# A change to a kernel

A Trainium2 kernel in raw Bass for eight cores. Each change is traced through the code before it is run; then its result is given, and at the end why.

## The inputs

From the reference program:

~~~python
kernel_name = 'mk_seq_postln_d1_jaxref_r8_28b925'
_drawn_inputs = setup_inputs
def setup_inputs(seed: int=0):
    np.random.seed(seed)
    _w = jnp.asarray
    def _L0_attn_setup():
        import math
        import jax, jax.numpy as jnp
        import numpy as np
        B, T, C, H = (8, 128, 128, 16)
        HD = C // H
        key = jax.random.key(seed)
        ks = jax.random.split(key, 7)
        return {'x': jax.random.normal(ks[0], (B, T, C), dtype=jnp.float32), 'Wattn': jax.random.normal(ks[1], (C, 3 * C), dtype=jnp.float32) * 0.02, 'battn': jax.random.normal(ks[2], (3 * C,), dtype=jnp.float32) * 0.02, 'Wproj': jax.random.normal(ks[3], (C, C), dtype=jnp.float32) * 0.02, 'bproj': jax.random.normal(ks[4], (C,), dtype=jnp.float32) * 0.02, 'embk': jax.random.normal(ks[5], (T, HD), dtype=jnp.float32) * 0.02, 'embv': jax.random.normal(ks[6], (T, HD), dtype=jnp.float32) * 0.02}
    _L0_attn_in = _L0_attn_setup()
    def _L0_ffn_setup():
        import jax, jax.numpy as jnp
        import numpy as np
        B, S, H, I, E_ROUTED, TOP_K = (8, 256, 128, 256, 8, 2)
        def _expert(x, Wg, Wu, Wd):
            return jax.nn.silu(x @ Wg.T) * (x @ Wu.T) @ Wd.T
        key = jax.random.key(seed)
        ks = jax.random.split(key, 9)
        s = 0.02
        return {'x': jax.random.normal(ks[0], (B, S, H), dtype=jnp.float32), 'Wg_s': jax.random.normal(ks[1], (I, H), dtype=jnp.float32) * s, 'Wu_s': jax.random.normal(ks[2], (I, H), dtype=jnp.float32) * s, 'Wd_s': jax.random.normal(ks[3], (H, I), dtype=jnp.float32) * s, 'Wg': jax.random.normal(ks[4], (E_ROUTED, I, H), dtype=jnp.float32) * s, 'Wu': jax.random.normal(ks[5], (E_ROUTED, I, H), dtype=jnp.float32) * s, 'Wd': jax.random.normal(ks[6], (E_ROUTED, H, I), dtype=jnp.float32) * s, 'Wr': jax.random.normal(ks[7], (E_ROUTED, H), dtype=jnp.float32) * s, 'rb': jnp.zeros((E_ROUTED,), dtype=jnp.float32)}
    _L0_ffn_in = _L0_ffn_setup()
    _d = {'L0_attn_x': _L0_attn_in['x'], 'L0_attn_Wattn': _L0_attn_in['Wattn'], 'L0_attn_battn': _L0_attn_in['battn'], 'L0_attn_Wproj': _L0_attn_in['Wproj'], 'L0_attn_bproj': _L0_attn_in['bproj'], 'L0_attn_embk': _L0_attn_in['embk'], 'L0_attn_embv': _L0_attn_in['embv'], 'L0_ffn_Wg_s': _L0_ffn_in['Wg_s'], 'L0_ffn_Wu_s': _L0_ffn_in['Wu_s'], 'L0_ffn_Wd_s': _L0_ffn_in['Wd_s'], 'L0_ffn_Wg': _L0_ffn_in['Wg'], 'L0_ffn_Wu': _L0_ffn_in['Wu'], 'L0_ffn_Wd': _L0_ffn_in['Wd'], 'L0_ffn_Wr': _L0_ffn_in['Wr'], 'L0_ffn_rb': _L0_ffn_in['rb']}
    _x0 = _d['L0_attn_x']
    _d['L0_attn_x'] = jax.random.normal(jax.random.fold_in(jax.random.key(seed), 1), (16, 256, 128), dtype=_x0.dtype)
    del _x0
    return _d
def setup_inputs(seed=0):
    import zlib
    import numpy as np
    out = dict(_drawn_inputs(seed))
    spreads = {'L0_ffn_rb': (0.0, 0.8)}
    factors = {'L0_attn_Wattn': 7.242,
     'L0_attn_battn': 8.0,
     'L0_attn_Wproj': 6.179,
     'L0_attn_bproj': 2.747,
     'L0_attn_embk': 8.0,
     'L0_attn_embv': 8.0,
     'L0_ffn_Wg_s': 6.703,
     'L0_ffn_Wu_s': 6.509,
     'L0_ffn_Wd_s': 6.449,
     'L0_ffn_Wg': 8.0,
     'L0_ffn_Wu': 8.0,
     'L0_ffn_Wd': 8.0,
     'L0_ffn_Wr': 8.0}
    for name, (base, spread) in spreads.items():
        noise = np.random.default_rng([zlib.crc32(name.encode()), seed]).standard_normal(out[name].shape)
        drawn = base * np.exp(spread * noise) if base else spread * noise
        out[name] = jnp.asarray(drawn.astype(out[name].dtype))
    for name, factor in factors.items():
        out[name] = (out[name] * factor).astype(out[name].dtype)
    return out
~~~

## The kernel

This version passes the check below. Parts that the changes do not touch are left out, as marked.

~~~python
from contextlib import ExitStack
import concourse.bass as bass
from concourse import mybir
ALU = mybir.AluOpType
ACT = mybir.ActivationFunctionType
AX = mybir.AxisListType
F32 = mybir.dt.float32
F16 = mybir.dt.float16
BF16 = mybir.dt.bfloat16
I32 = mybir.dt.int32
CORES = 8
P = 128
EPS = 1e-5
H = 16
class LayerNorm:
    STEPS = 10
    ROOT_BITS = float(0x5f3759df - (1 << 22))
    def __init__(self, sb, name, rows):
        self.rows = rows
        self.stats = sb(name + "_stats", [P, rows, 6], F32)
        self.mean_var = sb(name + "_mean_var", [P, rows, 2], F32)
        work = sb(name + "_work", [P, 4, rows], F32)
        self.half, self.root, self.prod, self.square = (work[:, i, :] for i in range(4))
    def before(self, step):
        made = [self.rows, self.rows, 1, 1, 1, 1, 1, 2, 2, 1]
        return sum(made[:step])
    def count(self):
        return self.before(self.STEPS)
# ... lines 29 to 61 left out
def layer_norm_apply(nc, dve, root_ready, value, dst, src, w, done):
    dve.wait_ge(root_ready, value)
    for i in range(w.rows):
        nc.vector.tensor_scalar(dst[:, i, :], src[:, i, :], w.mean_var[:, i, 0:1], w.root[:, i:i + 1], ALU.subtract,
                                ALU.mult).then_inc(done, 1)
def attention_and_experts(nc, x, first, Wkv, xT1, bv, Wp, bp, ekrows, evrows, Wup, Wdn, WrT, rb,
                          ident_in, masks_in, quad_mask_in, seld_in, causal_in, tri_in, out):
    B, T, C = x.shape
    D = C // H
    REL = T - P
    G = T // 8
    PAIRS = G // 2
    SCALE = 1.0 / float(D) ** 0.5
    QUADS = H // 4
    E1, I = Wup.shape[2], Wup.shape[3]
    E = E1 - 1
    TILES = B * T // P
    CH = T // P
    TOK = T
    UNITS = 2 * E1
    SUMS = E1 * CH
    RANK = 5
    LAG, KEPT = 4, 10
    HELD = 5
    FLUSH = 1
    assert B == 2 and C == P and T == 2 * P and D == 8 and I == 2 * P
    ctx = ExitStack()
    with ctx:
        def sem(name):
            return ctx.enter_context(nc.semaphore(name))
        def sb(name, shape, dt):
            return ctx.enter_context(nc.sbuf_tensor(name, shape, dt))
# ... lines 94 to 97 left out
        wdnh = sb("wdnh", [P, E1, 2, C], F16)
        wdnl = sb("wdnl", [P, E1, 2, C], F16)
# ... lines 100 to 112 left out
        ln2 = [LayerNorm(sb, f"ln2_{c}", CH) for c in range(B)]
        eps_col = sb("eps_col", [P, 1], F32)
        std = sb("std", [P, CH], F32)
# ... lines 116 to 123 left out
        weight = [sb(f"weight{c}", [P, CH, E1], F32) for c in range(B)]
# ... lines 125 to 138 left out
        ESW = T + 8
# ... lines 140 to 156 left out
        WB = [P * (g // (G // 2) + 1) for g in range(G)]
        PB = [sum(WB[:g]) for g in range(G)]
# ... lines 159 to 163 left out
        S = [ctx.enter_context(nc.psum_tensor(f"S{i}", [P, 512], F32)) for i in range(4)]
        TB = [ctx.enter_context(nc.psum_tensor(f"TB{i}", [P, 512], F32)) for i in range(3)]
        XB = ctx.enter_context(nc.psum_tensor("XB", [P, 512], F32))
        by_unit = qbd[:, :, :, :].rearrange("p a g c -> p (a g c)").bitcast(F32)
        acc = [by_unit[:, TOK * c:TOK * (c + 1)].rearrange("p (i c) -> p i c", i=CH) for c in range(0, 2)]
        res = [by_unit[:, TOK * c:TOK * (c + 1)].rearrange("p (i c) -> p i c", i=CH) for c in range(2, 4)]
        sg = [by_unit[:, TOK * i:TOK * (i + 1)] for i in range(4, 4 + HELD)]
        hid = [by_unit[:, TOK * i:TOK * (i + 1)] for i in range(4 + HELD, 4 + 2 * HELD)]
        hidh, hidl = ([quads[:, TOK * i:TOK * (i + 1)] for i in range(at, at + KEPT)] for at in (0, KEPT))
        SEL = TB + [XB]
        GU, DB = TB + S[0:2], S[2:4]
        rows = XB[:, 0:2 * C].rearrange("p (i c) -> p i c", i=2)
        LG = XB[:, T:T + TILES * E]
        qd = [nc.dram_tensor(f"qd{m}", [2, D, H, (T // 2, T)[m]], F16, kind="Internal").ap() for m in range(B)]
        qk_by_channel = [nc.dram_tensor(f"{name}_by_channel", [2, P, T], F16, kind="Internal").ap() for name in "qk"]
        y1d = [nc.dram_tensor(f"y1d{n}", [H // 4, P, T], F32, kind="Internal").ap() for n in range(B)]
        rdend = [nc.dram_tensor(f"rdend{n}", [H, T], F32, kind="Internal").ap() for n in range(B)]
        Z2_ROW = H * 2 * 4 * 8
        Y2_BLOCK = 32 * Z2_ROW + 4 * 8
        y2d = [nc.dram_tensor(f"y2d{n}", [4, Y2_BLOCK], F32, kind="Internal").ap() for n in range(B)]
        def by_channel(n):
            src = y1d[n][0, 0, 0:1]
            return bass.AP(tensor=src.tensor, offset=src.offset, ap=[[T, D], [32 * T, H], [1, T]])
        def own_windows(n, a, half):
            src = y2d[n][2 * a, 4 * 8 * half:4 * 8 * half + 1]
            return bass.AP(tensor=src.tensor, offset=src.offset, ap=[[2 * 4 * 8, D * H], [D * Z2_ROW + 8, 8], [1, 8]])
        def by_window(y):
            return y[:, :].rearrange("p (w a j) -> p a w j", a=2, j=8)
        def turned_windows(y):
            return y[:, :].rearrange("p (a w j) -> p a w j", a=2, j=8)
# ... lines 194 to 256 left out
        x1_done = sem("x1_done")
        rden_done = sem("rden_done")
        ysum_done = [sem("ysum_by_vector"), sem("ysum_by_gpsimd")]
        yT_done = [sem("yT_by_vector"), sem("yT_by_gpsimd")]
        xpb_done = sem("xpb_done")
        proj_ready = sem("proj_ready")
        xturn_ready = sem("xturn_ready")
        xh_done = sem("xh_done")
        xl_done = sem("xl_done")
        logit_ready = sem("logit_ready")
        logit_done = sem("logit_done")
        half_turned = sem("half_turned")
        gate_done = sem("gate_done")
        rank_chain = sem("rank_chain")
        ones_done = sem("ones_done")
        up_ready = sem("up_ready")
        silu_done = sem("silu_done")
        hid_done = sem("hid_done")
        hi_done = sem("hidh_done")
        lo_done = sem("hidl_done")
        down_ready = sem("down_ready")
        acc_done = sem("acc_done")
        ln2_chain = sem("ln2_chain")
        eps_ready = sem("eps_ready")
        std_done = sem("std_done")
        root_done = sem("root_done")
        lo_v = sem("hidl_by_vector")
        fin_done = sem("fin_done")
        stored = sem("stored")
        ORDER = [15, 14, 13, 12, 11, 10, 1, 0, 9, 8, 3, 2, 7, 6, 5, 4]
        assert sorted(ORDER) == list(range(PAIRS))
        def bank(o, n):
            return S[(o + 2 * n) % 4]
        GROUPS = [(28, 1), (28, 0), (24, 1), (24, 0), (20, 1), (20, 0), (0, 0), (16, 1), (16, 0), (4, 0), (12, 0),
                  (8, 0)]
        SLOT = [[4, 5, 6, 7, 8, 9, 10, 11, 12, 13, None, None], [3, 4, 5, 6, 8, 9, 10, 11, 12, 13, None, None]]
        NG = len(GROUPS)
        PT1_LAST = 7
        BY_DVE = [[2, 4, 7, 9], [1, 3, 4, 5, 7, 9, 10]]
        BY_ACT = [[i for i in range(NG) if i not in by_dve] for by_dve in BY_DVE]
        Y_ORDER = list(range(4))
        Y_ACT = Y_ORDER[0::2]
        Y_DVE = Y_ORDER[1::2]
        GP = G // 4
        PIECES = [3, 2, 0, 1]
        PIECE_AT = [0, 4, 6, 12]
        def count(g, gs):
            return sum(1 for j in gs if j <= g)
        def y_bank(i, n):
            if i < 2:
                return bank(i, n)
            return bank(2 + i % 2, n) if n else TB[i % 2]
        def y_ready_wait(eng, n, i):
            eng.wait_ge(y_ready, n * len(Y_ORDER) + Y_ORDER.index(i) + 1)
        def y_out_wait(eng, n, i):
            if i in Y_ACT:
                eng.wait_ge(y_out_a, n * len(Y_ACT) + Y_ACT.index(i) + 1)
            else:
                eng.wait_ge(y_out_v, n * len(Y_DVE) + Y_DVE.index(i) + 1)
        def group_out_wait(eng, n, g):
            done, by = (tr_out_a, BY_ACT) if g in BY_ACT[n] else (tr_out_v, BY_DVE)
            eng.wait_ge(done, sum(map(len, by[:n])) + count(g, by[n]))
        def spare_unit(n):
            return {B * E1 - 3: B * UNITS - HELD, B * E1 - 2: B * UNITS - HELD + 1}.get(n)
        def down_bank(n):
            spare = spare_unit(n)
            return DB[n % 2] if spare is None else GU[spare % HELD]
        def by_head(part, g0, groups):
            return (qbd[:, part, g0:g0 + groups, :].rearrange("p g (h t) -> p g h t", h=H),
                    qs[0][:, part, 8 * g0:8 * (g0 + groups)].rearrange("p (g t) -> p g t", t=8).unsqueeze(2)
                    .broadcast_to([P, groups, H, 8]),
                    masks[:, 0, :].rearrange("p (h t) -> p h t", h=H).unsqueeze(1).broadcast_to([P, groups, H, 8]))
        def by_token(m, p):
            return (q2[m][:, p * GP:p * GP + GP, :].rearrange("p g (h t) -> p g h t", h=H),
                    q2rep[m][:, :, 8 * p * GP:8 * (p + 1) * GP].rearrange("p h (g t) -> p g h t", t=8),
                    masks[:, 1, :].rearrange("p (h t) -> p h t", h=H).unsqueeze(1).broadcast_to([P, GP, H, 8]))
        def by_quad_head(quad):
            return (q_quad[:, quad, :, :].rearrange("p g (h t) -> p g h t", t=8),
                    q_spread[:, quad, :].rearrange("p (g t) -> p g t", t=8).unsqueeze(2).broadcast_to([P, G, 4, 8]),
                    quad_mask[:, :].rearrange("p (h t) -> p h t", t=8).unsqueeze(1).broadcast_to([P, G, 4, 8]))
        def normalise(ops, eng, n):
            eng.wait_ge(y1_back[n], 32)
            eng.wait_ge(y2_back[n], 4 * 16)
            ops.tensor_tensor(turned_windows(yT2[n]), by_window(yT1[n]), turned_windows(yT2[n]),
                              ALU.add).then_inc(ysum_done[n], 1)
            eng.wait_ge(ysum_done[n], 1)
            ops.tensor_tensor(by_window(yT1[n]), turned_windows(yT2[n]), by_window(rden[n]),
                              ALU.mult).then_inc(yT_done[n], 1)
        block = ctx.enter_context(nc.Block())
        @block.sync
        def _(sp):
            def spill_q(m):
                sp.wait_ge(qlo_done, m + 1)
                for a in range(2):
                    sp.dma_start(qd[m][a].rearrange("d h t -> h d t"),
                                 qs[m][:, a, 0:qd[m].shape[3]]).then_inc(q_spill[m], 16)
            def spread_q(m):
                sp.wait_ge(q_spill[m], 32)
                src = qd[m].rearrange("a d h t -> (a d) (h t)")
                sp.dma_start(q2rep[m][:, :, :].rearrange("p h t -> p (h t)"),
                             src.unsqueeze(1).broadcast_to([2 * D, 8, src.shape[1]])).then_inc(q2rep_in[m], 16)
            def spill_quads(i, part_done, src, spilled):
                sp.wait_ge(*part_done)
                sp.dma_start(qk_by_channel[i].rearrange("a c t -> c a t"), src[:, :, :]).then_inc(spilled, 16)
            def spread_quads(i, parts, dst, spilled, landed):
                sp.wait_ge(spilled, 16)
                for part, a in enumerate(parts):
                    sp.dma_start(dst[32 * part:32 * part + 32, :, :],
                                 qk_by_channel[i][a].rearrange("(q c) t -> c q t", q=QUADS)).then_inc(landed, 16)
            def spill_y1(n):
                y_out_wait(sp, n, 0)
                y_out_wait(sp, n, 1)
                sp.dma_start(y1d[n].rearrange("j p t -> p j t"), z1[:, :, :]).then_inc(y1_spill[n], 16)
            def back_y1(n):
                sp.wait_ge(y1_spill[n], 16)
                sp.dma_start(yT1[n][:, :], by_channel(n)).then_inc(y1_back[n], 16)
            def spill_rden(n):
                sp.wait_ge(sums_out, n + 1)
                sp.dma_start(rdend[n].rearrange("h (g t) -> g h t", t=8),
                             sums_turned[n][:, :].rearrange("g (h t) -> g h t", t=8)).then_inc(rden_spill[n], 16)
            def spread_rden(n):
                sp.wait_ge(rden_spill[n], 16)
                sp.dma_start(rden[n][:, :], rdend[n].unsqueeze(0).broadcast_to([D, H, T])).then_inc(y1_back[n], 16)
            def spill_y2(n):
                y_out_wait(sp, n, 2)
                y_out_wait(sp, n, 3)
                for quad in range(4):
                    at = slice(32 * quad, 32 * quad + 32)
                    sp.dma_start(y2d[n][quad, 0:32 * Z2_ROW].rearrange("(p f) -> p f", p=32),
                                 z2[at, :, :, :].rearrange("p h w j -> p (h w j)")).then_inc(y2_spill[n][quad // 2], 16)
            def back_y2(n):
                for a in range(2):
                    sp.wait_ge(y2_spill[n][a], 32)
                    for half in range(2):
                        at = P * a + T // 4 * half
                        sp.dma_start(yT2[n][:, at:at + T // 4].rearrange("p (w j) -> p w j", j=8),
                                     own_windows(n, a, half)).then_inc(y2_back[n], 16)
            def load_xb(n):
                sp.dma_start(xb[n][:, :, :], x[n].rearrange("(i p) c -> p i c", p=P)).then_inc(xb_in[n], 16)
# ... lines 396 to 413 left out
            sp.dma_start(evw[:, :, :, :, :].rearrange("p b j r d -> p (b j r d)"), evrows).then_inc(ev_in, 16)
            load_xb(0)
            load_xb(1)
            sp.dma_start(bp_bc[:, :], bp.partition_broadcast(P)).then_inc(bp_in, 16)
            sp.dma_start(wp[:, :], Wp).then_inc(wp_in, 16)
            sp.dma_start(wr32[:, :], WrT).then_inc(router_in, 16)
            sp.dma_start(rb_bc[:, :], rb.partition_broadcast(P)).then_inc(router_in, 16)
            sp.dma_start(tri[:, :, :].rearrange("p a b -> p (a b)"), tri_in).then_inc(router_in, 16)
            spill_rden(0)
            spill_y1(0)
            spread_rden(0)
            back_y1(0)
            spill_y2(0)
            back_y2(0)
            spill_rden(1)
            spill_y1(1)
            spread_rden(1)
            back_y1(1)
            spill_y2(1)
            back_y2(1)
            o = out.rearrange("b (i p) c -> p (b i) c", p=P)
            for c in range(B):
                sp.wait_ge(fin_done, (c + 1) * CH)
                sp.dma_start(o[:, c * CH:c * CH + CH, :], res[c][:, :, :]).then_inc(stored, 16)
            sp.wait_ge(stored, 16 * B)
        @block.gpsimd
        def _(pool):
            for base, width in ((0, P), (PB[G // 2], 2 * P)):
                by_group = prob[:, base:base + G // 2 * width].rearrange("p (g w) -> p g w", w=width)
                for part in range(2):
                    g = part * G // 4
                    nc.gpsimd.memset(by_group[:, g:g + G // 4, width - P + 8 * g + 16:width], 0.0).then_inc(prob_zeroed, 1)
            def residual(n):
                pool.wait_ge(xb_in[n], 16)
                nc.gpsimd.tensor_tensor(xpb[n][:, :, :], xb[n][:, :, :],
                                        bp_bc[:, :].unsqueeze(1).broadcast_to([P, 2, C]), ALU.add).then_inc(xpb_done, 1)
            def split_weights(i, hi, lo):
                pool.wait_ge(w32_in[i], 16)
                nc.gpsimd.tensor_copy(hi, w32[:, i % 2, :]).then_inc(w_hi_done, 1)
                pool.wait_ge(w_hi_done, i + 1)
                nc.gpsimd.tensor_tensor(lo, w32[:, i % 2, :], hi, ALU.subtract).then_inc(w_lo_done, 1)
            def load_weights(i, src):
                if i >= 2:
                    pool.wait_ge(w_lo_done, i - 1)
                pool.dma_start(w32[:, i % 2, :], src).then_inc(w32_in[i], 16)
            pool.wait_ge(k_spread_in, 4 * 16)
            pool.wait_ge(q2rep_in[1], 16)
            pool.wait_ge(ev_in, 16)
            for w in range(2):
                load_weights(w, Wup[:, w, :, :].rearrange("p e i -> p (e i)"))
            pool.wait_ge(bp_in, 16)
            residual(0)
            pool.wait_ge(q2_done, 2 + len(PIECES))
            split_weights(0, wuph[:, 0, :, :].rearrange("p e i -> p (e i)"),
                          wupl[:, 0, :, :].rearrange("p e i -> p (e i)"))
            pool.wait_ge(router_in, 3 * 16)
            nc.gpsimd.tensor_copy(wrh[:, :], wr32[:, :]).then_inc(wr_done, 1)
            residual(1)
            pool.wait_ge(wr_done, 1)
            nc.gpsimd.tensor_tensor(wrl[:, :], wr32[:, :], wrh[:, :], ALU.subtract).then_inc(wr_done, 1)
            split_weights(1, wuph[:, 1, :, :].rearrange("p e i -> p (e i)"),
                          wupl[:, 1, :, :].rearrange("p e i -> p (e i)"))
            pool.wait_ge(y2_back[0], 4 * 16)
            load_weights(2, Wdn.rearrange("p e a c -> p (e a c)"))
            pool.wait_ge(x1_done, 2)
            split_weights(2, wdnh[:, :, :, :].rearrange("p e a c -> p (e a c)"),
                          wdnl[:, :, :, :].rearrange("p e a c -> p (e a c)"))
            def low(n):
                pool.wait_ge(hi_done, n + 1)
                nc.gpsimd.tensor_tensor(hidl[n % KEPT][:, :], hid[n % HELD][:, :], hidh[n % KEPT][:, :],
                                        ALU.subtract).then_inc(lo_done, 1)
            for n in range(B * UNITS):
                low(n)
                if n == 2 * PROJECT_AT - 4:
                    normalise(nc.gpsimd, pool, 1)
        @block.tensor
        def _(pe):
            def keep_warm(times):
                for _ in range(times):
                    nc.tensor.matmul(TB[2][:, 0:P], warm[:, :], warm[:, :], start=True, stop=True)
            def project_q(m, bank_):
                pe.wait_ge(xT_in[m], 16)
                nc.tensor.matmul(bank_, wq, xTb[m][:, :], start=True, stop=True).then_inc(q_ready, 1)
            def project_k(m, bank_):
                pe.wait_ge(wk_scaled, 1)
                nc.tensor.matmul(bank_, wk, xTb[m][:, :], start=True, stop=True).then_inc(k_ready, 1)
            def project_v(m, bank_):
                for i in range(2):
                    last = nc.tensor.matmul(bank_[:, C * i:C * i + C], xTb[m][:, P * i:P * i + P], wv, start=True,
                                            stop=True)
                last.then_inc(v_ready, 1)
            def select(s):
                g = G - 4 * (s + 1)
                if s == 3:
                    pe.wait_ge(qlo_done, 2)
                    pe.wait_ge(klo_done, 2)
                for a in range(2):
                    pe.wait_ge((qbdh_v, qbdl_v)[a], min(s, 2) + 1)
                    last = nc.tensor.matmul(SEL[s][64 * a:64 * a + 64, :], seld[:, :],
                                            qbd[:, a, g:g + 4, :].rearrange("p g c -> p (g c)"),
                                            start=True, stop=True, tile_position=(0, 64 * a))
                last.then_inc(sel_ready, 1)
            def by_head_wait(n, o):
                if n == 0 and o in PIECE_AT[2:]:
                    pe.wait_ge(qbdh_v, PIECE_AT.index(o) + 2)
                    pe.wait_ge(qbdl_v, PIECE_AT.index(o) + 2)
                elif n and o == 0:
                    pe.wait_ge(quad_v, QUADS)
                    pe.wait_ge(k_spread_in, 4 * 16)
            def by_token_wait(n, o):
                if n == 0 and o in (0, 2, 4, 8):
                    pe.wait_ge(sel_done, (0, 2, 4, 8).index(o) + 1)
                if o in PIECE_AT:
                    i = PIECE_AT.index(o)
                    if n or i >= 2:
                        pe.wait_ge(q2_done, 2 + i + 1 if n else i - 1)
            def scores(n, o):
                j = ORDER[o]
# ... lines 532 to 625 left out
            def turn_sums(n):
                pe.wait_ge(rden_done, n + 1)
                nc.tensor.transpose(TB[2][0:G, 0:P], sums[n][:, :], ident[:, :]).then_inc(sums_ready, 1)
            def project_out(n):
                if n == 0:
                    pe.wait_ge(v_done, 2)
                else:
                    pe.wait_ge(xl_done, n)
                    pe.wait_ge(logit_done, n)
                pe.wait_ge(wp_in, 16)
                pe.wait_ge(yT_done[n], 1)
                for i in range(2):
                    last = nc.tensor.matmul(XB[:, C * i:C * i + C], yT1[n][:, P * i:P * i + P], wp[:, :], start=(i == 0),
                                            stop=True, skip_group_check=True)
                last.then_inc(proj_ready, 1)
            def turn_rows(n):
                pe.wait_ge(x1_done, 2 * n + 2)
                for i in range(2):
                    last = nc.tensor.transpose(XB[:, P * i:P * i + P], acc[n][:, i, :], ident[:, :])
                last.then_inc(xturn_ready, 1)
            def router(c):
                pe.wait_ge(xl_done, c + 1)
                pe.wait_ge(wr_done, 2)
                for t in range(c * CH, c * CH + CH):
                    o = LG[:, E * t:E * t + E]
                    xh, xl = xTh[:, P * t:P * t + P], xTl[:, P * t:P * t + P]
                    nc.tensor.matmul(o, xh, wrh[:, :], start=(t == c * CH), stop=False, skip_group_check=True)
                    nc.tensor.matmul(o, xh, wrl[:, :], start=False, stop=False, skip_group_check=True)
                    end = nc.tensor.matmul(o, xl, wrh[:, :], start=False, stop=True, skip_group_check=True)
                end.then_inc(logit_ready, 1)
            pe.wait_ge(warm_ready, 1)
            keep_warm(26)
# ... lines 658 to 712 left out
            def up(c, u):
# ... lines 714 to 720 left out
                    pe.wait_ge(sums_out, 2)
                elif n >= len(TB):
                    y_out_wait(pe, 1, n - len(TB) + 2)
                xh, xl = xTh[:, c * TOK:c * TOK + TOK], xTl[:, c * TOK:c * TOK + TOK]
                for w in range(2):
                    b = GU[n % HELD][:, w * TOK:w * TOK + TOK]
                    wh, wl = (t[:, w, e, P * half:P * half + P] for t in (wuph, wupl))
                    nc.tensor.matmul(b, wh, xh, start=(w == 0), stop=False, skip_group_check=True)
                    nc.tensor.matmul(b, wh, xl, start=False, stop=False, skip_group_check=True)
                    end = nc.tensor.matmul(b, wl, xh, start=False, stop=True, skip_group_check=True)
                end.then_inc(up_ready, 1)
            def down(n):
                spare = spare_unit(n)
                if spare is not None:
                    pe.wait_ge(hid_done, spare + 1)
                elif n >= 2:
                    pe.wait_ge(acc_done, (n - 1 if n < B * E1 - 1 else n - 3) * CH)
                else:
                    y_out_wait(pe, 1, n)
                pe.wait_ge(w_lo_done, 3)
                e = n % E1
                for half in range(2):
                    pe.wait_ge(hi_done, 2 * n + half + 1)
                    pe.wait_ge(lo_done, 2 * n + half + 1)
                    for i in range(CH):
                        hh, hl = (t[(2 * n + half) % KEPT][:, P * i:P * i + P] for t in (hidh, hidl))
                        o = down_bank(n)[:, P * i:P * i + P]
                        nc.tensor.matmul(o, hh, wdnh[:, e, half, :], start=(half == 0 and i == 0), stop=False,
                                         skip_group_check=True)
                        nc.tensor.matmul(o, hh, wdnl[:, e, half, :], start=False, stop=False, skip_group_check=True)
                        end = nc.tensor.matmul(o, hl, wdnh[:, e, half, :], start=False, stop=(half == 1),
                                               skip_group_check=True)
                end.then_inc(down_ready, 1)
            pe.wait_ge(w_lo_done, 2)
            for c in range(B):
                for e in range(E1):
                    n = c * E1 + e
                    up(c, 2 * e)
                    if n >= LAG and not c * E1 <= n < c * (E1 + FLUSH):
                        down(n - LAG)
                    up(c, 2 * e + 1)
                    if e == 0:
                        router(c)
                    if c == 0 and e == PROJECT_AT:
                        project_out(1)
                    if c == 0 and e == TURN_AT:
                        turn_rows(1)
                for n in range((c + 1) * E1 - LAG, (c + 1) * E1 - LAG + (FLUSH, LAG)[c]):
                    down(n)
        @block.scalar
        def _(act):
            def bias_q(m):
                act.wait_ge(q_ready, m + 1)
                if m:
                    act.wait_ge(k_ready, m + 1)
                nc.scalar.activation(qs[m][:, 0, :], XB[:, 0:T], ACT.Identity, bias=bqk_col[:, 0:1]).then_inc(qhi_done, 1)
            def bias_k(m, kb):
                act.wait_ge(k_ready, m + 1)
                nc.scalar.activation(ks[m][:, 0, :], kb, ACT.Identity, bias=bks_col[:, 0:1]).then_inc(khi_done, 1)
            def exps(n, o):
                j = ORDER[o]
                act.wait_ge(max_done, n * PAIRS + o + 1)
                if n and o in (0, 12):
                    act.wait_ge(tr_ready, n * NG - (2 if o == 0 else 0))
                W2 = 16 * (j + 1)
                for a in range(2):
                    g = 2 * j + a
                    last = nc.scalar.activation(prob[:, PB[g]:PB[g] + W2], bank(o, n)[:, 256 * a:256 * a + W2],
                                                ACT.Exp, bias=nmax[:, g:g + 1], accum_out=sums[n][:, g:g + 1])
                last.then_inc(exp_done, 1)
            def turned(n, i):
                g0, blk = GROUPS[i]
                act.wait_ge(tr_ready, n * NG + i + 1)
                dst = pt1[:, P * (g0 - G // 2):P * (g0 - G // 2) + 512] if blk else pt0[:, P * g0:P * g0 + 512]
                nc.scalar.activation(dst, TB[i % 3][:, :], ACT.Copy).then_inc(tr_out_a, 1)
            def take_y(n, i):
                y_ready_wait(act, n, i)
                if i == 0:
                    if n:
                        act.wait_ge(y1_spill[n - 1], 16)
                    nc.scalar.activation(z1[:, 0:2, :], bank(0, n)[:, :], ACT.Copy).then_inc(y_out_a, 1)
                else:
                    if n:
                        for half in range(2):
                            act.wait_ge(y2_spill[n - 1][half], 32)
                    j0 = 4 * (i - 2)
                    nc.scalar.activation(z2[:, :, :, j0:j0 + 4].rearrange("p h w j -> p j w h"),
                                         y_bank(i, n)[:, :].rearrange("p (j w h) -> p j w h", j=4, w=8),
                                         ACT.Copy).then_inc(y_out_a, 1)
            def take_sums(n):
                act.wait_ge(sums_ready, n + 1)
                nc.scalar.activation(sums_turned[n][:, :], TB[2][0:G, 0:P], ACT.Copy).then_inc(sums_out, 1)
            def rows_hi(n):
                act.wait_ge(xturn_ready, n + 1)
                nc.scalar.activation(xTh[:, n * T:n * T + T], XB[:, 0:T], ACT.Copy).then_inc(xh_done, 1)
            def gates(c):
                act.wait_ge(logit_done, c + 1)
                nc.scalar.activation(half_turn[:, c * CH:c * CH + CH, :], logit[:, c * CH:c * CH + CH, :], ACT.Tanh,
                                     scale=0.5).then_inc(half_turned, 1)
                act.wait_ge(half_turned, c + 1)
                nc.scalar.activation(gate[:, c * CH:c * CH + CH, :], half_turn[:, c * CH:c * CH + CH, :], ACT.Copy,
                                     scale=0.5, bias=0.5).then_inc(gate_done, 1)
            act.wait_ge(nmax_ready, 1)
            nc.scalar.activation(nmax[:, 0:1], nmax[:, 0:1], ACT.Exp)
            act.wait_ge(xT_in[0], 16)
            bias_q(0)
            act.wait_ge(bks_ready, 1)
            bias_k(0, S[3][:, 0:T])
            bias_q(1)
            bias_k(1, XB[:, T:2 * T])
            act.wait_ge(prob_zeroed, 4)
            for n in range(B):
                for o in range(2 * n, PAIRS):
# ... lines 834 to 843 left out
                else:
                    act.wait_ge(eps_ready, 1)
                    nc.scalar.activation(silu_warm[:, :], eps_col[:, :], ACT.Silu)
                take_y(n, 0)
# ... lines 848 to 851 left out
            def silu(n):
                act.wait_ge(up_ready, n + 1)
                if n >= HELD:
                    act.wait_ge(hid_done, n - HELD + 1)
                nc.scalar.activation(sg[n % HELD][:, :], GU[n % HELD][:, 0:TOK], ACT.Silu).then_inc(silu_done, 1)
            def hidden_hi(n):
                act.wait_ge(hid_done, n + 1)
                if n >= KEPT:
                    act.wait_ge(down_ready, (n - KEPT) // 2 + 1)
                nc.scalar.activation(hidh[n % KEPT][:, :], hid[n % HELD][:, :], ACT.Copy).then_inc(hi_done, 1)
            for c in range(B):
                for n in range(c * UNITS, (c + 1) * UNITS):
                    silu(n)
                    if n == 2 * TURN_AT:
                        rows_hi(1)
                    if n % UNITS:
                        hidden_hi(n - 1)
                    if n % UNITS == 2:
                        gates(c)
                hidden_hi((c + 1) * UNITS - 1)
            act.wait_ge(eps_ready, 1)
            nc.scalar.activation(root_warm[:, :], eps_col[:, :], ACT.Sqrt)
            act.wait_ge(ln2_chain, ln2[0].count() + ln2[1].before(2))
            nc.scalar.activation(std[:, :], ln2[1].mean_var[:, :, 1], ACT.Sqrt, bias=eps_col[:, 0:1]).then_inc(std_done, 1)
        @block.vector
        def _(dve):
            def split_lo(to, hi, bank_, bias, done):
                nc.vector.scalar_tensor_tensor(out=to, in0=bank_, scalar=bias, in1=hi, op0=ALU.add,
                                               op1=ALU.subtract).then_inc(done, 1)
            def split_q_lo(m):
                dve.wait_ge(qhi_done, m + 1)
                if m:
                    dve.wait_ge(khi_done, m + 1)
                split_lo(qs[m][:, 1, :], qs[m][:, 0, :], XB[:, 0:T], bqk_col[:, 0:1], qlo_done)
            def split_k_lo(m, kb):
                dve.wait_ge(khi_done, m + 1)
                split_lo(ks[m][:, 1, :], ks[m][:, 0, :], kb, bks_col[:, 0:1], klo_done)
            def take_v(m, vb):
                dve.wait_ge(v_ready, m + 1)
                nc.vector.tensor_tensor(v1[m][:, :, :, 0:D],
                                        vb[:, 0:2 * C].rearrange("p (b h d) -> p b h d", b=2, h=H),
                                        bv_bc[:, :].rearrange("p (h d) -> p h d", h=H).unsqueeze(1)
                                        .broadcast_to([P, 2, H, D]), ALU.add).then_inc(v_done, 1)
            def q_by_head(g0, groups):
                nc.vector.tensor_tensor(*by_head(0, g0, groups), ALU.mult).then_inc(qbdh_v, 1)
                if g0 == G - 4:
                    dve.wait_ge(qlo_done, 1)
                nc.vector.tensor_tensor(*by_head(1, g0, groups), ALU.mult).then_inc(qbdl_v, 1)
            def quads(first_quad):
                dve.wait_ge(q_spread_in, 4 * 16)
                dve.wait_ge(quad_mask_ready, 16)
                for quad in range(first_quad, first_quad + 2):
                    nc.vector.tensor_tensor(*by_quad_head(quad), ALU.mult).then_inc(quad_v, 1)
            def q_by_token(m, p):
                dve.wait_ge(q2rep_in[m], 16)
                nc.vector.tensor_tensor(*by_token(m, p), ALU.mult).then_inc(q2_done, 1)
            def take_selected(s):
                g = G - 4 * (s + 1)
                dve.wait_ge(sel_ready, s + 1)
                nc.vector.tensor_tensor(q2[0][:, g:g + 4, :], SEL[s][:, :].rearrange("p (g c) -> p g c", g=4),
                                        masks[:, 1, :].unsqueeze(1).broadcast_to([P, 4, P]), ALU.mult).then_inc(sel_done, 1)
            def maxima(n, o):
                j = ORDER[o]
                W2 = 16 * (j + 1)
                dve.wait_ge(score_ready, n * PAIRS + o + 1)
                nc.vector.tensor_reduce(nmax[:, 2 * j:2 * j + 2],
                                        bank(o, n)[:, :].rearrange("p (a w) -> p a w", a=2)[:, :, 0:W2],
                                        AX.X, ALU.max, negate=True).then_inc(max_done, 1)
            def turned(n, i):
                g0, blk = GROUPS[i]
                dve.wait_ge(tr_ready, n * NG + i + 1)
                dst = pt1[:, P * (g0 - G // 2):P * (g0 - G // 2) + 512] if blk else pt0[:, P * g0:P * g0 + 512]
                nc.vector.tensor_copy(dst, TB[i % 3][:, :]).then_inc(tr_out_v, 1)
            def take_y(n, i):
# ... lines 926 to 930 left out
                else:
                    if n:
                        for half in range(2):
                            dve.wait_ge(y2_spill[n - 1][half], 32)
                    j0 = 4 * (i - 2)
                    nc.vector.tensor_copy(z2[:, :, :, j0:j0 + 4].rearrange("p h w j -> p j w h"),
                                          y_bank(i, n)[:, :].rearrange("p (j w h) -> p j w h", j=4, w=8)).then_inc(y_out_v, 1)
            def invert(n):
                dve.wait_ge(exp_done, (n + 1) * PAIRS)
                nc.vector.reciprocal(sums[n][:, :], sums[n][:, :]).then_inc(rden_done, 1)
            def first_norm_step(n, step):
                if step == 0:
                    dve.wait_ge(proj_ready, n + 1)
                    dve.wait_ge(xpb_done, n + 1)
                    nc.vector.tensor_tensor(xpb[n][:, :, :], rows, xpb[n][:, :, :], ALU.add).then_inc(residual_done, 1)
                elif step <= LayerNorm.STEPS:
                    layer_norm_step(nc, dve, ln_chain, n * ln[0].count(), xpb[n], lambda i: (residual_done, n + 1), ln[n],
                                    step - 1)
                else:
                    layer_norm_apply(nc, dve, ln_chain, (n + 1) * ln[0].count(), acc[n], xpb[n], ln[n], x1_done)
            def rows_lo(n):
                dve.wait_ge(xh_done, n + 1)
                nc.vector.tensor_tensor(xTl[:, n * T:n * T + T], XB[:, 0:T], xTh[:, n * T:n * T + T],
                                        ALU.subtract).then_inc(xl_done, 1)
            def add_bias(c):
                dve.wait_ge(logit_ready, c + 1)
                nc.vector.tensor_tensor(logit[:, c * CH:c * CH + CH, :],
                                        LG[:, E * CH * c:E * CH * (c + 1)].rearrange("p (t e) -> p t e", e=E),
                                        rb_bc[:, :].unsqueeze(1).broadcast_to([P, CH, E]), ALU.add).then_inc(logit_done, 1)
            nc.vector.memset(warm[:, :], 0.0).then_inc(warm_ready, 1)
            for c in range(B):
                nc.vector.memset(weight[c][:, :, 0:1], 1.0).then_inc(ones_done, 1)
            nc.vector.memset(eps_col[:, :], EPS).then_inc(eps_ready, 1)
            nc.vector.memset(nmax[:, :], 0.0).then_inc(nmax_ready, 1)
            for m in range(B):
                nc.vector.memset(v1[m][:, :, :, D:32], 0.0).then_inc(v_rest_ready, 1)
            nc.vector.memset(ekl[64:P, :], 0.0).then_inc(ek_ready, 1)
            dve.wait_ge(xT_in[0], 16)
            nc.vector.tensor_scalar(bks_col[:, :], bqk_col[:, 1:2], SCALE, None, ALU.mult).then_inc(bks_ready, 1)
            dve.wait_ge(wkv_in, 16)
            nc.vector.tensor_scalar(wk, wk, SCALE, None, ALU.mult).then_inc(wk_scaled, 1)
            dve.wait_ge(ek_in, 16)
            nc.vector.tensor_scalar(ekh[:, :], ek32[:, :], ek32[:, 0:1], None, ALU.subtract).then_inc(ek_ready, 1)
            split_q_lo(0)
            dve.wait_ge(masks_ready, 16)
# ... lines 976 to 1031 left out
            def hidden(n):
                dve.wait_ge(silu_done, n + 1)
                if n >= HELD:
                    dve.wait_ge(lo_done, n - HELD + 1)
                nc.vector.tensor_tensor(hid[n % HELD][:, :], sg[n % HELD][:, :], GU[n % HELD][:, TOK:2 * TOK],
                                        ALU.mult).then_inc(hid_done, 1)
            def add(n):
                c, e = n // E1, n % E1
                dve.wait_ge(down_ready, n + 1)
                if e == 0:
                    dve.wait_ge(rank_chain, (c + 1) * RANK)
                    dve.wait_ge(ones_done, 2)
                    dve.wait_ge(x1_done, 2 * c + 2)
                for i in range(CH):
                    if e:
                        dve.wait_ge(acc_done, (n - 1) * CH + i + 1)
                    nc.vector.scalar_tensor_tensor(out=acc[c][:, i, :], in0=down_bank(n)[:, P * i:P * i + P],
                                                   scalar=weight[c][:, i, e:e + 1], in1=acc[c][:, i, :],
                                                   op0=ALU.mult, op1=ALU.add).then_inc(acc_done, 1)
            def rank_step(c, step):
                mine = gate[:, c * CH:c * CH + CH, :].unsqueeze(3).broadcast_to([P, CH, E, E])
# ... lines 1053 to 1058 left out
                elif step == 2:
                    dve.wait_ge(rank_chain, c * RANK + 2)
                    nc.vector.tensor_tensor(eq, eq, tri[:, :, :].unsqueeze(1).broadcast_to([P, CH, E, E]),
                                            ALU.mult).then_inc(rank_chain, 1)
                elif step == 3:
                    dve.wait_ge(rank_chain, c * RANK + 3)
                    nc.vector.tensor_reduce(rank[:, :, :], ahead[:, :, :, :, :].rearrange("p t e k f -> p t e (k f)"), AX.X,
                                            ALU.add).then_inc(rank_chain, 1)
                elif step == 4:
                    dve.wait_ge(rank_chain, c * RANK + 4)
                    nc.vector.scalar_tensor_tensor(out=weight[c][:, :, 1:E1], in0=rank[:, :, :], scalar=1.5,
                                                   in1=gate[:, c * CH:c * CH + CH, :], op0=ALU.is_lt,
                                                   op1=ALU.mult).then_inc(rank_chain, 1)
            def finish_step(c, step):
                if step < LayerNorm.STEPS:
                    layer_norm_step(nc, dve, ln2_chain, c * ln2[0].count(), acc[c],
                                    lambda i: (acc_done, (c + 1) * SUMS - CH + i + 1), ln2[c], step)
                else:
                    layer_norm_apply(nc, dve, ln2_chain, (c + 1) * ln2[0].count(), res[c], acc[c], ln2[c], fin_done)
            def between(n, slot):
                c, e = n // E1, n % E1
                at = 3 * e + slot
                if at == 1:
                    add_bias(c)
                if 4 <= at < 4 + RANK:
                    rank_step(c, at - 4)
                if c == 0:
                    first = at - (3 * PROJECT_AT + 2)
                    if 0 <= first < 4:
                        for step in range(3 * first, 3 * first + 3):
                            first_norm_step(1, step)
                    if at == 3 * TURN_AT:
                        rows_lo(1)
                if c == 1:
                    first = at - (3 * (LAG - 1) + 1)
                    if 0 <= first <= LayerNorm.STEPS:
                        finish_step(0, first)
            for c in range(B):
                for e in range(E1):
                    n = c * E1 + e
                    hidden(2 * n)
                    between(n, 0)
                    if n >= LAG and not c * E1 <= n < c * (E1 + FLUSH):
                        add(n - LAG)
                    between(n, 1)
                    hidden(2 * n + 1)
                    between(n, 2)
                for n in range((c + 1) * E1 - LAG, (c + 1) * E1 - LAG + (FLUSH, LAG)[c]):
                    add(n)
            for step in range(2):
                finish_step(1, step)
            dve.wait_ge(std_done, 1)
            nc.vector.reciprocal(ln2[1].root, std[:, :]).then_inc(root_done, 1)
            layer_norm_apply(nc, dve, root_done, 1, res[1], acc[1], ln2[1], fin_done)
PROJECT_AT, TURN_AT = 5, 8
def build_program(inputs):
    nc = bass.Bass("TRN2", target_bir_lowering=False)
    args = {name: nc.dram_tensor(f"in_{name}", shape, mybir.dt.from_np(dtype), kind="ExternalInput").ap()
            for name, (shape, dtype) in inputs.items()}
    out = nc.dram_tensor("out_0", inputs["x"][0], F32, kind="ExternalOutput").ap()
    attention_and_experts(nc, *args.values(), out)
    return nc
def kernel(L0_attn_x, L0_attn_Wattn, L0_attn_battn, L0_attn_Wproj, L0_attn_bproj, L0_attn_embk,
           L0_attn_embv, L0_ffn_Wg_s, L0_ffn_Wu_s, L0_ffn_Wd_s, L0_ffn_Wg, L0_ffn_Wu, L0_ffn_Wd,
           L0_ffn_Wr, L0_ffn_rb):
    import ml_dtypes
    import numpy as np
    from concourse.bass_utils import run_bass_kernel_spmd
    f = lambda a: np.ascontiguousarray(np.asarray(a))
    x = f(L0_attn_x)
    B, T, C = x.shape
    mine = B // CORES
    E = L0_ffn_Wr.shape[0]
    bqkv = f(L0_attn_battn)
    last = L0_attn_embk.shape[0] - 1
    p = np.arange(128)
    dist = np.clip((p[:64, None] % 8) + T - 8 - np.arange(T + 8), 0, last)
    ekrows = np.tile(f(L0_attn_embk)[dist, p[:64, None] // 8], (2, 1))
# ... lines 1137 to 1164 left out
    for core in range(CORES):
# ... lines 1166 to 1173 left out
~~~

## The check

Each version is built for the chip and then run in the instruction-level simulator with its race detector on. The run must end, and the outputs must be finite and agree with the reference within bounds. A version can fail by a data race, a semaphore race, a deadlock, NaN or inf, wrong values, a read of memory that it has not written, or a refusal by the build. The simulator fills memory that was never written with NaN and refuses most reads of bytes that still belong to an earlier tile.

## Change 1, to the kernel above

~~~diff
--- before.py
+++ after.py
@@ -275,6 +275,7 @@
         hi_done = sem("hidh_done")
         lo_done = sem("hidl_done")
         down_ready = sem("down_ready")
+        last_down = sem("last_down_by_row_tile")
         acc_done = sem("acc_done")
         ln2_chain = sem("ln2_chain")
         eps_ready = sem("eps_ready")
@@ -321,6 +322,10 @@
         def down_bank(n):
             spare = spare_unit(n)
             return DB[n % 2] if spare is None else GU[spare % HELD]
+        def down_out(n, i):
+            if n == B * E1 - 1 and i:
+                return XB[:, 0:P]
+            return down_bank(n)[:, P * i:P * i + P]
         def by_head(part, g0, groups):
             return (qbd[:, part, g0:g0 + groups, :].rearrange("p g (h t) -> p g h t", h=H),
                     qs[0][:, part, 8 * g0:8 * (g0 + groups)].rearrange("p (g t) -> p g t", t=8).unsqueeze(2)
@@ -432,10 +437,12 @@
             spill_y2(1)
             back_y2(1)
             o = out.rearrange("b (i p) c -> p (b i) c", p=P)
-            for c in range(B):
-                sp.wait_ge(fin_done, (c + 1) * CH)
-                sp.dma_start(o[:, c * CH:c * CH + CH, :], res[c][:, :, :]).then_inc(stored, 16)
-            sp.wait_ge(stored, 16 * B)
+            sp.wait_ge(fin_done, CH)
+            sp.dma_start(o[:, 0:CH, :], res[0][:, :, :]).then_inc(stored, 16)
+            for i in range(CH):
+                sp.wait_ge(fin_done, CH + i + 1)
+                sp.dma_start(o[:, CH + i:CH + i + 1, :], res[1][:, i:i + 1, :]).then_inc(stored, 16)
+            sp.wait_ge(stored, 16 * (1 + CH))
         @block.gpsimd
         def _(pool):
             for base, width in ((0, P), (PB[G // 2], 2 * P)):
@@ -739,18 +746,29 @@
                     y_out_wait(pe, 1, n)
                 pe.wait_ge(w_lo_done, 3)
                 e = n % E1
-                for half in range(2):
-                    pe.wait_ge(hi_done, 2 * n + half + 1)
-                    pe.wait_ge(lo_done, 2 * n + half + 1)
+                def product(half, i):
+                    hh, hl = (t[(2 * n + half) % KEPT][:, P * i:P * i + P] for t in (hidh, hidl))
+                    o = down_out(n, i)
+                    alone = n == B * E1 - 1
+                    nc.tensor.matmul(o, hh, wdnh[:, e, half, :], start=(half == 0 and (i == 0 or alone)), stop=False,
+                                     skip_group_check=True)
+                    nc.tensor.matmul(o, hh, wdnl[:, e, half, :], start=False, stop=False, skip_group_check=True)
+                    return nc.tensor.matmul(o, hl, wdnh[:, e, half, :], start=False, stop=(half == 1),
+                                            skip_group_check=True)
+                if n < B * E1 - 1:
+                    for half in range(2):
+                        pe.wait_ge(hi_done, 2 * n + half + 1)
+                        pe.wait_ge(lo_done, 2 * n + half + 1)
+                        for i in range(CH):
+                            end = product(half, i)
+                    end.then_inc(down_ready, 1)
+                else:
+                    pe.wait_ge(hi_done, 2 * n + 2)
+                    pe.wait_ge(lo_done, 2 * n + 2)
+                    pe.wait_ge(logit_done, B)
                     for i in range(CH):
-                        hh, hl = (t[(2 * n + half) % KEPT][:, P * i:P * i + P] for t in (hidh, hidl))
-                        o = down_bank(n)[:, P * i:P * i + P]
-                        nc.tensor.matmul(o, hh, wdnh[:, e, half, :], start=(half == 0 and i == 0), stop=False,
-                                         skip_group_check=True)
-                        nc.tensor.matmul(o, hh, wdnl[:, e, half, :], start=False, stop=False, skip_group_check=True)
-                        end = nc.tensor.matmul(o, hl, wdnh[:, e, half, :], start=False, stop=(half == 1),
-                                               skip_group_check=True)
-                end.then_inc(down_ready, 1)
+                        product(0, i)
+                        product(1, i).then_inc(last_down, 1)
             pe.wait_ge(w_lo_done, 2)
             for c in range(B):
                 for e in range(E1):
@@ -871,8 +889,10 @@
                 hidden_hi((c + 1) * UNITS - 1)
             act.wait_ge(eps_ready, 1)
             nc.scalar.activation(root_warm[:, :], eps_col[:, :], ACT.Sqrt)
-            act.wait_ge(ln2_chain, ln2[0].count() + ln2[1].before(2))
-            nc.scalar.activation(std[:, :], ln2[1].mean_var[:, :, 1], ACT.Sqrt, bias=eps_col[:, 0:1]).then_inc(std_done, 1)
+            for i in range(CH):
+                act.wait_ge(ln2_chain, ln2[0].count() + 2 * i + 2)
+                nc.scalar.activation(std[:, i:i + 1], ln2[1].mean_var[:, i, 1:2], ACT.Sqrt,
+                                     bias=eps_col[:, 0:1]).then_inc(std_done, 1)
         @block.vector
         def _(dve):
             def split_lo(to, hi, bank_, bias, done):
@@ -1103,13 +1123,26 @@
                     between(n, 1)
                     hidden(2 * n + 1)
                     between(n, 2)
-                for n in range((c + 1) * E1 - LAG, (c + 1) * E1 - LAG + (FLUSH, LAG)[c]):
+                for n in range((c + 1) * E1 - LAG, (c + 1) * E1 - LAG + (FLUSH, LAG - 1)[c]):
                     add(n)
-            for step in range(2):
-                finish_step(1, step)
-            dve.wait_ge(std_done, 1)
-            nc.vector.reciprocal(ln2[1].root, std[:, :]).then_inc(root_done, 1)
-            layer_norm_apply(nc, dve, root_done, 1, res[1], acc[1], ln2[1], fin_done)
+            last = ln2[1]
+            for i in range(CH):
+                n, at = B * E1 - 1, ln2[0].count() + 2 * i
+                dve.wait_ge(last_down, i + 1)
+                dve.wait_ge(acc_done, (n - 1) * CH + i + 1)
+                nc.vector.scalar_tensor_tensor(out=acc[1][:, i, :], in0=down_out(n, i),
+                                               scalar=weight[1][:, i, E:E1], in1=acc[1][:, i, :],
+                                               op0=ALU.mult, op1=ALU.add).then_inc(acc_done, 1)
+                dve.wait_ge(acc_done, n * CH + i + 1)
+                nc.vector.bn_stats(last.stats[:, i, :], acc[1][:, i, :]).then_inc(ln2_chain, 1)
+                dve.wait_ge(ln2_chain, at + 1)
+                nc.vector.bn_aggr(last.mean_var[:, i, :], last.stats[:, i, :]).then_inc(ln2_chain, 1)
+            for i in range(CH):
+                dve.wait_ge(std_done, i + 1)
+                nc.vector.reciprocal(last.root[:, i:i + 1], std[:, i:i + 1]).then_inc(root_done, 1)
+                dve.wait_ge(root_done, i + 1)
+                nc.vector.tensor_scalar(res[1][:, i, :], acc[1][:, i, :], last.mean_var[:, i, 0:1], last.root[:, i:i + 1],
+                                        ALU.subtract, ALU.mult).then_inc(fin_done, 1)
 PROJECT_AT, TURN_AT = 5, 8
 def build_program(inputs):
     nc = bass.Bass("TRN2", target_bir_lowering=False)
~~~

### Trace

1. Hunks in the diff's order.
 - New semaphore `last_down`.
 - New `down_out(n, i)`: for n = B*E1-1 and i = 1 it gives `XB[:, 0:P]`, otherwise the old slice.
 - SP: res[1] is stored in two row DMAs, and `stored` is awaited at 16 * 3.
 - PE `down`: `product` is factored out, and the last expert goes row by row over S[3] and XB with `last_down`.
 - ACT: the final Sqrt is split into two columns, `std_done` 1 and 2.
 - DVE: the last drain makes three adds. The last add, bn_stats, bn_aggr, reciprocal and apply are written out per row on acc_done, ln2_chain, root_done and fin_done.

2. Constants. E = 8, E1 = 9, B = 2, CH = 2, UNITS = 18, so the last n is 17. `spare_unit` gives 15 -> 31 and 16 -> 32, so down_bank is GU[1] = TB[1] and GU[2] = TB[2]. down_bank(17) = DB[1] = S[3]. down_bank(14) = S[2], and down_bank(13) = S[3].

3. Is `product` the same as before for n < 17? `alone` is false, so start is true only at half 0, i 0. The loop order is half then i, with both waits in each half, and `end` is the last i = 1 matmul. The behaviour is unchanged. At n = 0 the target is S[2] columns 0:128 and 128:256. At n = 9 it is S[3] in the same form.

4. For n = 17, may S[3] be overwritten? The retained wait is `acc_done (n - 3) * CH` = 28. Adds 0 to 13 give 28 increments, so add(13), the last reader of S[3], has finished. Add(14) reads S[2], add(15) TB[1] and add(16) TB[2]. No DVE read falls in a bank that PE writes in down(17).

5. May XB be overwritten? From project_out on, its earlier contents are the project_out rows, the turned rows and the logits.
 - The rows are read by DVE in first_norm_step(1), and turn_rows(1) waits for x1_done 4, which follows that read.
 - The turned rows are read by ACT rows_hi(1) and then by DVE rows_lo(1). router(1) waits `xl_done` 2, which follows xh_done.
 - The logits are read by add_bias(1), which gives logit_done 2. The new line `pe.wait_ge(logit_done, B)` covers it.
 - In c = 1 the only printed PE writer of XB is router(1), earlier on the same queue. GU and DB do not contain XB.
 So the bank has no outstanding reader.

6. Flags. For i = 0, product(0,0) starts with start=True on S[3]. Two more matmuls accumulate, then product(1,0) adds three with start=False. For i = 1 the same happens on XB. By the Trainium skill's PSUM page, a start clears the whole bank's written bits over its quadrants. Each row has its own bank here, so the start for row 1 cannot disturb row 0. On XB no group is open, because the logits are finished. The sum holds the same six terms in the same order per row.

7. Waits on the operands. hi_done 36 and lo_done 36 are required before any product. ACT gives hi_done 36 in `hidden_hi((c + 1) * UNITS - 1)`, which needs hid_done 36 and down_ready (35-10)//2+1 = 13. Pool's low(35) gives lo_done 36 from hi_done 36. None of these depends on down(17). Dropping the half-0 waits loses nothing, since 36 includes 35. The wait on w_lo_done stays.

8. down_ready now ends at 17. Waiters: hidden_hi asks at most 13, and add(16) asks 17. The old add(17) that asked 18 is no longer called, because the DVE drain at c = 1 runs n = 14, 15, 16. For c = 0 it is still n = 5 only. PE's drain still runs 14 to 17, so down(17) is issued once.

9. The last add. `last_down` 1 comes from product(1,0) and 2 from product(1,1). PE matmuls complete in program order by the TensorE page, so value 1 means that all six on S[3] are done. While DVE reads S[3], PE may write XB, which is a different bank. XB is read only after value 2.
 The acc waits are 33 and 34: add(16) raised the count from 32 to 34, so each row's previous write is covered. The new increments give 35 and 36, awaited as `n * CH + i + 1` = 34+1 and 34+2. The scalar `weight[1][:, i, 8:9]` is [P,1], the same column that e = 8 used, and add(9) on this queue already waited for rank_chain 10. The operands are one PSUM and one SBUF tensor with an SBUF output, which is legal for VectorE.

10. ln2_chain. count() = 2+2+1+1+1+1+1+2+2+1 = 14. finish_step(0) runs at 10 to 20, within 27 slots, so the chain stands at 14. The body of layer_norm_step is left out, so the 14 rests on `made`.
 Row 0: stats -> 15, wait 15, aggr -> 16. Row 1: stats -> 17, wait 17, aggr -> 18. All increments are on DVE, a strict FIFO queue, and each threshold needs every increment up to it, so no other increment can meet it. Sizes: stats [P,6] from [P,128], and aggr [P,6] -> [P,2], matching the allocations.

11. ACT. It waits 14+2 = 16 for i = 0 and 18 for i = 1, exactly aggr(0) and aggr(1). It reads mean_var[:, i, 1:2], [P,1], and writes std[:, i:i+1]. DVE may be writing row 1 of mean_var while ACT reads row 0, but the bytes differ. Can ACT and DVE wait on each other? DVE issues both aggrs before its first std_done wait, so no cycle forms.

12. DVE tail. Does the apply read mean_var without a wait, given that same-engine read-after-write is unsafe for a pointer scalar? std_done i+1 is raised only after ACT saw ln2_chain at aggr(i), and DVE waits for it, so that write is ordered. root is written by the reciprocal, then root_done i+1 is awaited. std is ordered by std_done. acc[1] row i was awaited at 35 and 36. The old code used one two-column reciprocal with root_done 1; now the values are 1 and 2, one increment each.

13. Stores. fin_done is 2 after finish_step(0), then 3 and 4. SP waits for 2, 3 and 4. The slices `o[:, 2+i:3+i, :]` and `res[1][:, i:i+1, :]` are both [128,1,128], and together they cover rows 2 and 3 of (b i). The row-0 DMA reads bytes disjoint from DVE's row-1 write. The three DMAs share `stored`, but only the full total 48 is awaited. No intermediate value is used, so the Trainium skill's DMA warning about a shared semaphore does not bite.

14. Names and space. `down_out` is defined beside down_bank, before the blocks. `last`, `n` and `at` in the DVE function shadow nothing that printed helpers use, since add and between set their own. No SBUF or PSUM is added. One more semaphore is added to the printed set.

15. Weighing. No step led to a fault. The riskiest new access is PE writing XB for the last expert, where logits and turned rows lived. It is closed by `pe.wait_ge(logit_done, B)` together with router(1)'s `xl_done` wait. The next riskiest is the mean_var pointer read, closed through std_done. The remaining doubt lies in the left-out layer_norm_step and unseen uses of these semaphores. The forecast is that the version passes.

Verdict before the run: it passes the check (chance of passing: 93 in 100).

### Result

The version passed the check.

## Why change 1 passed

A near version failed with a data race:

~~~text
PsumBankConflict: PSUM bank conflict (core 0): DVE READ(S3) and the earlier PE WRITE(S3) both use PSUM bank 3, partitions 0-31, and nothing orders them: the earlier instruction is PE instruction #1174 and engine DVE is only synchronized with PE instructions through #1168.
Prior Instruction I-1727 :  PE Matmult out=[dt.float32@S3_set+128:[[512, 128], [1, 128]]] in=[dt.float16@wdnh_set+2176:[[2304, 128], [1, 128]], dt.float16@quads_set+3968:[[6144, 128], [1, 128]]] start_tensor_calc=False stop_tensor_calc=True tile_size=(128, 128) tile_position=(0, 0)  update:S[last_down_by_row_tile]++1
[cut]
~~~

From that version to this one:

~~~diff
--- before.py
+++ after.py
@@ -323,4 +323,8 @@
             spare = spare_unit(n)
             return DB[n % 2] if spare is None else GU[spare % HELD]
+        def down_out(n, i):
+            if n == B * E1 - 1 and i:
+                return XB[:, 0:P]
+            return down_bank(n)[:, P * i:P * i + P]
         def by_head(part, g0, groups):
             return (qbd[:, part, g0:g0 + groups, :].rearrange("p g (h t) -> p g h t", h=H),
@@ -745,6 +749,7 @@
                 def product(half, i):
                     hh, hl = (t[(2 * n + half) % KEPT][:, P * i:P * i + P] for t in (hidh, hidl))
-                    o = down_bank(n)[:, P * i:P * i + P]
-                    nc.tensor.matmul(o, hh, wdnh[:, e, half, :], start=(half == 0 and i == 0), stop=False,
+                    o = down_out(n, i)
+                    alone = n == B * E1 - 1
+                    nc.tensor.matmul(o, hh, wdnh[:, e, half, :], start=(half == 0 and (i == 0 or alone)), stop=False,
                                      skip_group_check=True)
                     nc.tensor.matmul(o, hh, wdnl[:, e, half, :], start=False, stop=False, skip_group_check=True)
@@ -761,4 +766,5 @@
                     pe.wait_ge(hi_done, 2 * n + 2)
                     pe.wait_ge(lo_done, 2 * n + 2)
+                    pe.wait_ge(logit_done, B)
                     for i in range(CH):
                         product(0, i)
@@ -1125,5 +1131,5 @@
                 dve.wait_ge(last_down, i + 1)
                 dve.wait_ge(acc_done, (n - 1) * CH + i + 1)
-                nc.vector.scalar_tensor_tensor(out=acc[1][:, i, :], in0=down_bank(n)[:, P * i:P * i + P],
+                nc.vector.scalar_tensor_tensor(out=acc[1][:, i, :], in0=down_out(n, i),
                                                scalar=weight[1][:, i, E:E1], in1=acc[1][:, i, :],
                                                op0=ALU.mult, op1=ALU.add).then_inc(acc_done, 1)
~~~

The riskiest choice is letting VectorE read row 0 of the last expert while TensorE is still issuing row 1. `last_down` 1 covers only the six matmuls of row 0, so the two rows must not share a bank.

In the near version both rows lay in `S[3]`. The message names I-1727: it writes `S3_set+128` from `wdnh_set+2176` (e = 8, half 1) and `quads_set+3968` (`hidl` slot 5, columns from 128), so it is the last matmul of row 1. DVE is synchronized through PE #1168 while this is #1174, exactly row 1's six matmuls later. The columns differed, but the rule, stated by the message and by the Trainium skill's PSUM page, goes by bank and quadrant.

`down_out` puts row 1 in `XB[:, 0:P]`. With `alone`, row 1 gets its own `start=True`, so it overwrites `XB[:, 0:P]`, where projected and turned rows once lay, whatever the written bits there hold. The logits lie in other columns, from `T` on.

XB's old readers are finished: `rows_lo(1)` through `xl_done` 2 in `router(1)`, and `add_bias(1)` through `pe.wait_ge(logit_done, B)`. In the passing kernel before this change, one `down_ready` increment after all twelve matmuls held DVE back.

On a chip. No chip run of this version is shown, and a pass in the simulator leaves that open.

The trace in hindsight. The forecast was right. Step 9 decided it, by seeing that DVE reads S[3] while PE writes XB; steps 5 and 6 supplied XB's old readers and the separate start. The recount holds: `acc_done` 28 before down(17), 33 to 36 at the last adds, 14 chain increments followed by 16 and 18, 48 on `stored`. Step 10 rested on the left-out body of `layer_norm_step`, taking 14 from `made`; the pass agrees with that count. The result also settles, for the simulator, the doubt about unseen uses of these semaphores.

To carry over. To carry over: when a single completion signal after a group of matmuls is split so that a reader starts on the first part early, check that the later matmuls write a different PSUM bank or quadrant, that the old readers there are waited for, and that their group has its own start where written bits may be set.
